# A change to a kernel

A Trainium2 kernel in Tile for eight cores. Each change is traced through the code before it is run; then its result is given, and at the end why.

## The inputs

From the reference program:

~~~python
kernel_name = 'mk_adj_resnorm_d4_adj_r2_f6f165'
~~~

The reference program's inputs, by name, type and shape, before any split over the cores:

~~~text
x: bfloat16 [4096, 128]
adj: bfloat16 [4096, 4096]
L0_gnn_W1: bfloat16 [128, 128]
L0_gnn_f1: bfloat16 [4096]
L0_gnn_W2: bfloat16 [128, 128]
L0_gnn_f2: bfloat16 [4096]
L1_gnn_beta: bfloat16 [1]
L2_gnn_W_msg: bfloat16 [128, 128]
L2_gnn_b_msg: bfloat16 [128]
L2_gnn_W_ih: bfloat16 [384, 128]
L2_gnn_W_hh: bfloat16 [384, 128]
L2_gnn_b_ih: bfloat16 [384]
L2_gnn_b_hh: bfloat16 [384]
L3_gnn_W_self: bfloat16 [128, 128]
L3_gnn_W_neigh: bfloat16 [128, 128]
~~~

## The kernel

This version passes the check below.

~~~python
import concourse.bass as bass
from concourse import mybir
F32 = mybir.dt.float32
BF16 = mybir.dt.bfloat16
ALU = mybir.AluOpType
ACT = mybir.ActivationFunctionType
ENG = mybir.EngineType
ROWS = ("core_a", "core_b", "hbm")
GROUP = [list(range(8))]
EPS = 1e-5
EPS_N = 1e-7 * EPS / (128.0 + 1e-7)
CHUNKS = ((0, 1), (1, 1), (2, 2))
OUTS = ((0, 2), (2, 1), (3, 1))
def input_shard_spec():
    return {
        "adj": (ROWS, None),
        "L0_gnn_f1": (ROWS,),
        "L0_gnn_f2": (ROWS,),
    }
def kernel(tc, ins, outs):
    nc = tc.nc
    x, adj, out = ins["x"], ins["adj"], outs[0]
    V, S, T, G = nc.vector, nc.scalar, nc.tensor, nc.gpsimd
    with (
        tc.sbuf_pool(name="const", bufs=1) as const,
        tc.sbuf_pool(name="work", bufs=2) as work,
        tc.psum_pool(name="accp", bufs=1) as accp,
    ):
        ones = const.tile([128, 128], BF16, name="ones")
        V.memset(ones[:], 1.0)
        ident = const.tile([128, 128], BF16, name="ident")
        G.affine_select(out=ident[:], in_=ones[:], compare_op=ALU.is_equal, fill=0.0, base=0,
                        pattern=[[-1, 128]], channel_multiplier=1)
        epsc = const.tile([128, 1], F32, name="epsc")
        V.memset(epsc[:], EPS)
        mhalf = const.tile([128, 4], F32, name="mhalf")
        V.memset(mhalf[:], -0.5)
        adjn = const.tile([128, 8, 4, 512], BF16, name="adjn")
        xall = const.tile([128, 8, 4, 128], BF16, name="xall")
        adjv = adj[:, :].rearrange("(p t) (r c) -> p r t c", t=4, c=512)
        xv = x[:, :].rearrange("(r p t) d -> p r t d", p=128, t=4)
        w = {}
        def load_w(eng, *ks):
            for k in ks:
                w[k] = const.tile([128, 128], BF16, name=k)
                eng.dma_start(out=w[k][:], in_=ins[k][:, :])
        f1 = const.tile([128, 4], BF16, name="f1")
        def load_adj(r, a=0, b=4):
            nc.sync.dma_start(out=adjn[:, r, a:b, :], in_=adjv[:, r, a:b, :])
        def load_x(r):
            nc.sync.dma_start(out=xall[:, r, :, :], in_=xv[:, r, :, :])
        load_adj(0, 0, 2)
        load_adj(0, 2, 4)
        load_x(0)
        for r in range(1, 8):
            if r == 6:
                nc.sync.dma_start(out=f1[:], in_=ins["L0_gnn_f1"][:].rearrange("(p t) -> p t", t=4))
                load_w(nc.sync, "L0_gnn_W1")
            if r == 7:
                load_x(7)
                load_adj(7, 0, 2)
                load_adj(7, 2, 4)
            else:
                load_adj(r)
                load_x(r)
        load_w(nc.sync, "L0_gnn_W2")
        f2 = const.tile([128, 4], BF16, name="f2")
        nc.sync.dma_start(out=f2[:], in_=ins["L0_gnn_f2"][:].rearrange("(p t) -> p t", t=4))
        beta = const.tile([128, 1], BF16, name="beta")
        nc.sync.dma_start(out=beta[:], in_=ins["L1_gnn_beta"][:].unsqueeze(0).to_broadcast([128, 1]))
        for k in ("L2_gnn_W_ih", "L2_gnn_W_hh"):
            w[k] = const.tile([128, 3, 128], BF16, name=k)
            nc.sync.dma_start(out=w[k][:], in_=ins[k][:, :].rearrange("(g p) d -> p g d", p=128))
        load_w(nc.sync, "L2_gnn_W_msg", "L3_gnn_W_self", "L3_gnn_W_neigh")
        pid = nc.sync.partition_id()
        xloc = const.tile([128, 4, 128], BF16, name="xloc")
        nc.sync.dma_start(out=xloc[:], in_=x[bass.ds(pid * 512, 512), :].rearrange("(p t) d -> p t d", t=4))
        bmsg = const.tile([128, 1], BF16, name="bmsg")
        nc.sync.dma_start(out=bmsg[:], in_=ins["L2_gnn_b_msg"][:].rearrange("(p o) -> p o", o=1))
        bih = const.tile([128, 3], BF16, name="bih")
        nc.sync.dma_start(out=bih[:], in_=ins["L2_gnn_b_ih"][:].rearrange("(g p) -> p g", p=128))
        bhh = const.tile([128, 3], BF16, name="bhh")
        nc.sync.dma_start(out=bhh[:], in_=ins["L2_gnn_b_hh"][:].rearrange("(g p) -> p g", p=128))
        AT = const.tile([128, 8, 4, 512], BF16, name="AT")
        ET = const.tile([128, 8, 4, 512], BF16, name="ET")
        sets = []
        for k in range(3):
            sets.append([const.tile([128, 8, n * 130], BF16, name="g%d_%d" % (k, c)) for c, (_, n) in enumerate(CHUNKS)])
        names = {"s1": 0, "xw2": 1, "s2": 0, "xn": 1, "x1": 2, "x2": 0, "x3": 1, "fin": 2}
        wid = {n: (130 if n in ("x1", "xw2") else 128) for n in names}
        chs = {n: (OUTS if n == "fin" else CHUNKS) for n in names}
        gfull = {n: [sets[s][c] for c in range(3)] for n, s in names.items()}
        gat = {n: [gfull[n][c][:, :, 0:chs[n][c][1] * wid[n]] for c in range(3)] for n in names if n != "fin"}
        mine = {n: [const.tile([128, chs[n][c][1], wid[n]], BF16, name="m_%s%d" % (n, c)) for c in range(3)] for n in names}
        mine["x2"] = [mine["x2"][c][:] for c in range(2)] + [mine["x2"][2][:, k:k + 1, :] for k in range(2)]
        gat["x2"] = gat["x2"][:2] + [gfull["x2"][2][:, :, k * 128:(k + 1) * 128] for k in range(2)]
        gfull["fin"] = [sets[2][2], sets[0][2], sets[0][2]]
        gat["fin"] = [sets[2][2][:, :, 0:256], sets[0][2][:, :, 0:128], sets[0][2][:, :, 128:256]]
        for c in range(3):
            V.memset(mine["x1"][c][:, :, 128:130], 1.0)
            V.memset(mine["xw2"][c][:, :, 128:130], 1.0)
        cc_cm = tc.collective(replica_groups=GROUP, shared_outs=[g[:] for s in sets for g in s], sems=4 * len(names))
        cc = cc_cm.__enter__()
        order = list(names)
        def gather(n, c):
            sem = cc.sems[order.index(n) * 4 + c]
            inc = cc.remote_dma_broadcast_einops(gat[n][c], mine[n][c][:, :, :].rearrange("p t d -> p (t d)"),
                                                 remote_sem=sem, repeat="R p f -> S p R f")
            cc.wait_inc(sem, inc, acquire=[gat[n][c]])
        def xj(n, c, r, tt):
            wd = wid[n]
            return gfull[n][c][:, r, tt * wd:(tt + 1) * wd]
        plan = []
        def at(t, fn, *a):
            plan.append((t, len(plan), fn, a))
        def chain(t, steps):
            for d, fn in steps:
                at(t, fn)
                t += d + 0.2
            return t
        def run():
            for t, _, fn, a in sorted(plan, key=lambda e: e[:2]):
                fn(*a)
        pools = {}
        def open_pool(key, **kw):
            cm = tc.psum_pool(name=key, **kw)
            pools[key] = (cm, cm.__enter__())
        def close_pool(key):
            pools.pop(key)[0].__exit__(None, None, None)
        def bank(shape, dt, name):
            return pools["pp"][1].tile(shape, dt, name=name, tag="pp")
        ms = tc.manual_schedule(engines={ENG.PE, ENG.DVE, ENG.Activation, ENG.Pool})
        ms.__enter__()
        open_pool("pp", bufs=4)
        wtmp = const.tile([128, 4], BF16, name="wtmp")
        S.activation(wtmp[:], ones[:, 0:4], ACT.Exp)
        pwarm = bank([128, 512], F32, "pwarm")
        for k in range(23):
            T.matmul(pwarm[:, 0:128], ones[:], ones[:], start=True, stop=True)
        acc1 = [accp.tile([128, n * 128], F32, name="a%d" % c, tag="a%d" % c) for c, (_, n) in enumerate(CHUNKS)]
        amx = const.tile([128, 4, 512], BF16, name="amx")
        def load_tr(r, h):
            if r == 7 and h == 1:
                for g in range(2):
                    pt = bank([128, 2, 256], BF16, "pt")
                    for t in range(2):
                        for q in range(2):
                            T.transpose(pt[:, q, t * 128:(t + 1) * 128], adjn[:, r, 2 * h + t, 2 * g + q:512:4], ident[:])
                    (V.tensor_copy if g else S.copy)(AT[:, r, 2 * g:2 * g + 2, 256:512], pt[:])
                return
            pt = bank([128, 4, 256], BF16, "pt")
            for t in range(2):
                for q in range(4):
                    T.transpose(pt[:, q, t * 128:(t + 1) * 128], adjn[:, r, 2 * h + t, q:512:4], ident[:])
            o = AT[:, r, :, h * 256:(h + 1) * 256]
            if h == 0:
                V.tensor_copy(o, pt[:])
            else:
                S.copy(o, pt[:])
        def load_max(r):
            if r == 1:
                V.tensor_tensor(amx[:], adjn[:, 0, :, :], adjn[:, 1, :, :], ALU.max)
            elif r > 1:
                V.tensor_tensor(amx[:], amx[:], adjn[:, r, :, :], ALU.max)
        def load_mm(r, gs):
            for g in gs:
                t0, nt = CHUNKS[g]
                for t in range(4):
                    T.matmul(acc1[g][:], xall[:, r, t, :], AT[:, r, t, t0 * 128:(t0 + nt) * 128],
                             start=(r == 0 and t == 0), stop=(r == 7 and t == 3))
        load_tr(0, 0)
        load_tr(0, 1)
        for r in range(1, 7):
            load_tr(r, 0)
            load_tr(r, 1)
            load_max(r)
            load_mm(r - 1, (0, 1, 2))
        load_tr(7, 0)
        load_max(7)
        load_mm(6, (0, 1))
        T1 = 20.0
        MM = 0.066
        def proj_chain(n, wt, c, accs, relu, scale):
            t0, nt = CHUNKS[c]
            h = {}
            def a():
                h["y"] = work.tile([128, nt * 128], BF16, name="yT%d" % c)
                if relu:
                    V.tensor_scalar(h["y"][:], accs[c][:], 0.0, None, ALU.max)
                elif c < 2:
                    S.copy(h["y"][:], accs[c][:])
                else:
                    V.tensor_copy(h["y"][:], accs[c][:])
            def b():
                h["p"] = bank([128, nt, 128], F32, "ps")
                for k in range(nt):
                    T.matmul(h["p"][:, k, :], h["y"][:, k * 128:(k + 1) * 128], wt[:], start=True, stop=True)
            def d():
                if scale is None:
                    V.tensor_copy(mine[n][c][:, :, 0:128], h["p"][:])
                else:
                    V.tensor_tensor(mine[n][c][:, :, 0:128], h["p"][:],
                                    scale[:, t0:t0 + nt].unsqueeze(2).to_broadcast([128, nt, 128]), ALU.mult)
                gather(n, c)
            return [(0.26, a), (0.1, b), (0.26, d)]
        at(T1, load_mm, 7, (0,))
        at(T1 + 0.26, load_mm, 7, (1,))
        at(T1 + 0.52, load_mm, 6, (2,))
        at(T1 + 1.04, load_tr, 7, 1)
        at(T1 + 2.1, load_mm, 7, (2,))
        for c, off in enumerate((0.45, 0.75, 2.8)):
            chain(T1 + off, proj_chain("s1", w["L0_gnn_W1"], c, acc1, False, f1))
        def stage(n, natural, T0, posts, width=128, seeded=None, gaps=(0, 0), planned=False):
            accs = []
            gs = [(t * 128, 128) for t in range(4)] if natural else [(t0 * 128, k * 128) for t0, k in CHUNKS]
            def mm(g, c, r, tt, st, sp):
                if not accs:
                    accs.extend(accp.tile([128, width if natural else wd_], F32, name="a%d" % q, tag="a%d" % q)
                                for q, (_, wd_) in enumerate(gs))
                if seeded and st:
                    seeded(g, accs)
                a = AT[:, r, CHUNKS[c][0] + tt, gs[g][0]:gs[g][0] + gs[g][1]]
                st = st and not seeded
                if natural:
                    T.matmul(accs[g][:], a, gfull[n][c][:, r, tt * wid[n]:tt * wid[n] + width], start=st, stop=sp)
                else:
                    T.matmul(accs[g][:], xj(n, c, r, tt), a, start=st, stop=sp)
            t = T0
            done = []
            for c in range(3):
                if c:
                    t += gaps[c - 1]
                for g in range(len(gs)):
                    nj = 8 * CHUNKS[c][1]
                    for k in range(nj):
                        at(t, mm, g, c, k % 8, k // 8, c == 0 and k == 0, c == 2 and k == nj - 1)
                        t += gs[g][1] / 128 * MM
                    if c == 2:
                        done.append(t)
            for k, td in enumerate(done):
                (put if planned else chain)(td + (0.0 if planned else 0.2), posts(k, accs))
            return t
        def warm(t0, t1, every, pool, tag):
            h = {}
            def go():
                if not h:
                    h["t"] = pool().tile([128, 128], F32, name="wm", tag=tag)
                T.matmul(h["t"][:], ones[:], ones[:], start=True, stop=True)
            t = t0
            while t < t1:
                at(t, go)
                t += every
        am = const.tile([128, 4], BF16, name="am")
        amrow = const.tile([128, 512], BF16, name="amrow")
        bwrow = const.tile([128, 512], BF16, name="bwrow")
        bw = const.tile([128, 4], BF16, name="bw")
        hold = {}
        def spread(key, src, dst):
            def a():
                d = work.tile([128, 4, 128], BF16, name="dg")
                V.tensor_tensor(d[:], ident[:].unsqueeze(1).to_broadcast([128, 4, 128]),
                                src[:].unsqueeze(2).to_broadcast([128, 4, 128]), ALU.mult)
                hold[key] = d
            def b():
                hold[key, 1] = bank([128, 512], F32, "pr")
                T.matmul(hold[key, 1][:], ones[:], hold[key][:].rearrange("p t d -> p (t d)"), start=True, stop=True)
            def c():
                V.tensor_copy(dst[:], hold[key, 1][:])
            return [(0.4, a), (0.5, b), (0.4, c)]
        def rm1():
            V.tensor_tensor(amx[:, :, 0:256], amx[:, :, 0:256], amx[:, :, 256:512], ALU.max)
            V.tensor_tensor(amx[:, :, 0:128], amx[:, :, 0:128], amx[:, :, 128:256], ALU.max)
            V.tensor_reduce(am[:], amx[:, :, 0:128], mybir.AxisListType.X, ALU.max)
        f2f = const.tile([128, 4], F32, name="f2f")
        def bw1():
            V.tensor_copy(f2f[:], f2[:])
            c2 = work.tile([128, 4], F32, name="c2")
            V.tensor_scalar(c2[:], am[:], 1.0, 1e9, ALU.subtract, ALU.mult)
            V.tensor_tensor(c2[:], c2[:], c2[:], ALU.mult)
            b2 = work.tile([128, 3], F32, name="b2")
            V.tensor_copy(b2[:, 0:1], beta[:])
            V.tensor_scalar(b2[:, 1:2], beta[:], b2[:, 0:1], float(2.0 ** 50), ALU.mult, ALU.mult)
            V.tensor_scalar(b2[:, 2:3], beta[:], 1.0 / (128.0 + 1e-7), None, ALU.mult)
            V.tensor_scalar(bw[:], c2[:], b2[:, 1:2], b2[:, 2:3], ALU.is_lt, ALU.mult)
        difs = {}
        def f_dif(r, h, eng):
            d = work.tile([128, 2, 512], BF16, name="dif", bufs=4)
            eng.tensor_tensor(d[:], AT[:, r, 2 * h:2 * h + 2, :], amrow[:].unsqueeze(1).to_broadcast([128, 2, 512]), ALU.subtract)
            difs[r, h] = d
        def f_exp(r, h):
            S.activation(ET[:, r, 2 * h:2 * h + 2, :], difs[r, h][:], ACT.Exp, scale=1e9)
        todo = [(r, h) for h in range(2) for r in range(8)]
        def exps(t, k, eng=V):
            for q in range(k):
                if todo:
                    rh = todo.pop(0)
                    at(t, f_dif, *rh, eng)
                    t += 0.65 if eng is V else 1.9
                    at(t + 0.15, f_exp, *rh)
        wT = const.tile([128, 7, 128], BF16, name="wT")
        brz = const.tile([128, 2], F32, name="brz")
        bmsgf = const.tile([128, 1], F32, name="bmsgf")
        bin_ = const.tile([128, 1], F32, name="bin_")
        bhn = const.tile([128, 1], F32, name="bhn")
        cen = const.tile([128, 128], BF16, name="cen")
        wsi = const.tile([128, 2, 128], BF16, name="wsi")
        w3h = const.tile([128, 384], BF16, name="w3h")
        def gc1():
            pw = bank([128, 8, 128], BF16, "pw")
            T.transpose(pw[:, 0, :], w["L2_gnn_W_msg"][:], ident[:])
            for g in range(3):
                T.transpose(pw[:, 1 + g, :], w["L2_gnn_W_ih"][:, g, :], ident[:])
                T.transpose(pw[:, 4 + g, :], w["L2_gnn_W_hh"][:, g, :], ident[:])
            hold["pw"] = pw
        def gc1v():
            V.tensor_copy(wT[:], hold["pw"][:, 0:7, :])
            V.tensor_scalar(cen[:], ident[:], 1.0 / 128.0, None, ALU.subtract)
            V.tensor_copy(wsi[:, 0, :], w["L3_gnn_W_neigh"][:])
            V.tensor_tensor(wsi[:, 1, :], w["L3_gnn_W_self"][:], ident[:], ALU.add)
        def gc2():
            pc = bank([128, 3, 128], F32, "pc")
            T.matmul(pc[:, 0, :], cen[:], ident[:], start=True, stop=True)
            T.matmul(pc[:, 1, :], cen[:], wsi[:, 0, :], start=True, stop=True)
            T.matmul(pc[:, 2, :], cen[:], wsi[:, 1, :], start=True, stop=True)
            V.tensor_scalar(w3h[:], pc[:].rearrange("p a b -> p (a b)"), 0.5, None, ALU.mult)
            V.tensor_tensor(brz[:], bih[:, 0:2], bhh[:, 0:2], ALU.add)
            V.tensor_scalar(brz[:], brz[:], 0.5, None, ALU.mult)
            V.tensor_copy(bmsgf[:], bmsg[:])
            V.tensor_copy(bin_[:], bih[:, 2:3])
            V.tensor_scalar(bhn[:], bhh[:, 2:3], 0.5, None, ALU.mult)
        rdeg = const.tile([128, 4], F32, name="rdeg")
        T2 = T1 + 3.5
        at(T1 + 3.2, gc1)
        at(T1 + 3.8, rm1)
        chain(T1 + 5.5, spread("am", am, amrow))
        exps(T2 + 4.1, 2)
        T3 = stage("s1", False, T2, lambda c, accs: proj_chain("xw2", w["L0_gnn_W2"], c, accs, True, None))
        exps(T2 + 7.6, 1)
        def post3(t, accs):
            c = min(t, 2)
            def a():
                V.tensor_scalar(mine["s2"][c][:, t - CHUNKS[c][0], :], accs[t][:, 0:128], f2f[:, t:t + 1], None, ALU.mult)
                if t != 2:
                    gather("s2", c)
            def b():
                V.tensor_scalar(rdeg[:, t:t + 1], accs[t][:, 128:129], 1.0, None, ALU.max)
            return [(0.3, a), (0.1, b)]
        at(T3 + 1.2, bw1)
        exps(T3 + 1.6, 2, G)
        exps(T3 + 2.1, 2)
        at(T3 + 3.4, gc1v)
        at(T3 + 4.2, gc2)
        T4 = stage("xw2", True, T3, post3, width=129)
        for q in range(3):
            exps(T4 - 2.8 + 1.06 * q, 1)
        chain(T4 + 0.5, spread("bw", bw, bwrow))
        exps(T4 + 1.0, 2, G)
        at(T4 + 1.0, lambda: V.reciprocal(rdeg[:], rdeg[:]))
        exps(T4 + 2.0, 5)
        qT = const.tile([128, 512], BF16, name="qT")
        def bn(z, key):
            hold[key, "st"] = work.tile([128, 6], F32, name="st", bufs=6)
            V.bn_stats(hold[key, "st"][:], z)
        def aggr(key):
            hold[key] = work.tile([128, 2], F32, name="mv", bufs=8)
            V.bn_aggr(hold[key][:], hold[key, "st"][:])
        def add_eps(o, key, eps):
            V.tensor_scalar(o, hold[key][:, 1:2], float(eps), None, ALU.add)
        def pow_(key, k):
            hold[key, "rs"] = work.tile([128, k], F32, name="rs%d" % k, bufs=6)
            G.tensor_tensor(hold[key, "rs"][:], hold[key, "ve"][:], mhalf[:, 0:k], ALU.pow)
        def ve(key, k):
            hold[key, "ve"] = work.tile([128, k], F32, name="ve%d" % k, bufs=6)
        def norm(o, z, key, r):
            V.tensor_scalar(o, z, hold[key][:, 0:1], r, ALU.subtract, ALU.mult)
        def put(t, steps):
            for o, fn in steps:
                at(t + o, fn)
        def post4(t, accs):
            c = min(t, 2)
            k = t - CHUNKS[c][0]
            key = ("4", t)
            pair = ("4p", t // 2)
            sl = slice(t * 128, (t + 1) * 128)
            h = {}
            def b():
                aggr(key)
                ve(key, 1)
                add_eps(hold[key, "ve"][:], key, EPS_N)
                if t % 2 == 0:
                    ve(pair, 2)
                add_eps(hold[pair, "ve"][:, t % 2:t % 2 + 1], key, EPS)
            def d():
                h["xn"] = work.tile([128, 128], BF16, name="xn")
                norm(h["xn"][:], accs[t][:], key, hold[key, "rs"][:])
            def e():
                if t < 2:
                    h["pt"] = bank([128, 128], BF16, "ptq")
                else:
                    h["pt"] = accp.tile([128, 128], BF16, name="ptq%d" % t, tag="a%d" % (t - 2))
                T.transpose(h["pt"][:], h["xn"][:], ident[:])
            def f():
                S.copy(mine["xn"][c][:, k, :], h["pt"][:])
                if t != 2:
                    gather("xn", c)
            def g():
                V.tensor_tensor(qT[:, sl], h["pt"][:], bwrow[:, sl], ALU.mult)
            def i():
                norm(mine["x1"][c][:, k, 0:128], accs[t][:], key, hold[pair, "rs"][:, t % 2:t % 2 + 1])
                if t != 2:
                    gather("x1", c)
            R = accs
            steps = [(0.2, lambda: bn(accs[t][:], key)), (0.53, b), (0.95, lambda: pow_(key, 1)), (1.65, d), (2.12, e),
                     (2.4, f), (2.45, g)]
            if t % 2:
                steps.append((1.75, lambda: pow_(pair, 2)))
            steps.append((3.6 - 1.06 * (t % 2) + 0.3 * (t % 2), i))
            return steps
        T5 = stage("s2", True, T4, post4, planned=True,
                   seeded=lambda g, accs: T.matmul(accs[g][:], ident[:], xloc[:, g, :], start=True, stop=False))
        att_cm = tc.sbuf_pool(name="att", bufs=3)
        def open_att():
            close_pool("pp")
            open_pool("sps", bufs=2, reuse_waits="tile")
            pools["att"] = (att_cm, att_cm.__enter__())
        oacc = []
        def open_o():
            oacc.extend(accp.tile([128, 129], F32, name="o%d" % t, tag="a%d" % t) for t in range(4))
        units = []
        for half in range(2):
            for c in range(2):
                for r in (0, 4):
                    units.append((half * 256, 2, [(c, r + q, 0) for q in range(4)]))
            if half == 0:
                for r in (0, 2, 4, 6):
                    units.append((0, 2, [(2, r + q // 2, q % 2) for q in range(4)]))
        for t in (2, 3):
            for r in (0, 4):
                units.append((t * 128, 1, [(2, r + q // 2, q % 2) for q in range(8)]))
        nu = len(units)
        Ps = {}
        def scores(k):
            i0, nt, bl = units[k]
            sp = pools["sps"][1].tile([128, len(bl), nt * 128], F32, name="sp", tag="sp")
            for q, (c, r, tt) in enumerate(bl):
                T.matmul(sp[:, q, :], xj("xn", c, r, tt), qT[:, i0:i0 + nt * 128], start=True, stop=True)
            e = pools["att"][1].tile([128, len(bl), nt * 128], BF16, name="e")
            S.activation(e[:], sp[:], ACT.Exp)
            Ps[k] = e
        def mask(k):
            i0, nt, bl = units[k]
            e = Ps[k]
            P = pools["att"][1].tile([128, len(bl), nt * 128], BF16, name="P")
            c, r, _ = bl[0]
            if c < 2:
                V.tensor_tensor(P[:], e[:], ET[:, r:r + 4, c, i0:i0 + nt * 128], ALU.mult)
            else:
                V.tensor_tensor(P[:].rearrange("p (a b) i -> p a b i", b=2), e[:].rearrange("p (a b) i -> p a b i", b=2),
                                ET[:, r:r + len(bl) // 2, 2:4, i0:i0 + nt * 128], ALU.mult)
            Ps[k] = P
        first = [True] * 4
        def pv_mm(k):
            i0, nt, bl = units[k]
            for t in range(i0 // 128, i0 // 128 + nt):
                lastu = max(q for q in range(nu) if units[q][0] <= t * 128 < units[q][0] + units[q][1] * 128)
                o = t * 128 - i0
                for q, (c, r, tt) in enumerate(bl):
                    T.matmul(oacc[t][:], Ps[k][:, q, o:o + 128], gfull["x1"][c][:, r, tt * 130:tt * 130 + 129],
                             start=first[t], stop=(k == lastu and q == len(bl) - 1))
                    first[t] = False
        TA = T5 + 1.2
        UN = 1.06
        tk = lambda k: TA + UN * k
        at(TA - 0.1, open_att)
        at(tk(2) + 0.35, open_o)
        for k in range(nu):
            at(tk(k), scores, k)
            at(tk(k) + 1.75, mask, k)
            at(tk(k) + 2.52, pv_mm, k)
        T6 = tk(nu - 1) + 3.05
        def post5(T0, ts):
            n = len(ts)
            key = ("5", ts[0])
            zs = {}
            def a(t):
                zs[t] = work.tile([128, 128], F32, name="z", bufs=4)
                zs[t, 1] = work.tile([128, 1], F32, name="rz", bufs=4)
                V.reciprocal(zs[t, 1][:], oacc[t][:, 128:129])
            def b(t):
                c = min(t, 2)
                V.scalar_tensor_tensor(zs[t][:], oacc[t][:, 0:128], zs[t, 1][:], mine["x1"][c][:, t - CHUNKS[c][0], 0:128], ALU.mult, ALU.add)
            def d(k):
                if k == 0:
                    ve(key, n)
                add_eps(hold[key, "ve"][:, k:k + 1], ("5", ts[k], 1), EPS)
            def e(k):
                t = ts[k]
                norm(mine["x2"][t][:, 0, :], zs[t][:], ("5", t, 1), hold[key, "rs"][:, k:k + 1])
                gather("x2", t)
            for k, t in enumerate(ts):
                at(T0 + 0.08 * k, a, t)
                at(T0 + 0.25 + 0.3 * k, b, t)
                at(T0 + 0.65 + 0.3 * k, lambda t: bn(zs[t][:], ("5", t, 1)), t)
                at(T0 + 1.0 + 0.3 * k, lambda t: aggr(("5", t, 1)), t)
                at(T0 + 1.2 + 0.3 * k, d, k)
                at(T0 + 2.3 + 0.3 * k, e, k)
            at(T0 + 1.45 + 0.3 * (n - 1), pow_, key, n)
        post5(tk(7) + 3.2, (0, 1))
        post5(tk(13) + 3.2, (2,))
        post5(tk(15) + 3.2, (3,))
        def close_att():
            close_pool("sps")
            open_pool("pp", bufs=4, reuse_waits="tile")
        at(T6, close_att)
        x2T = const.tile([128, 512], BF16, name="x2T")
        hn = const.tile([128, 512], BF16, name="hn")
        def prep6(c):
            t0, nt = CHUNKS[c]
            sl = slice(t0 * 128, (t0 + nt) * 128)
            h = {}
            def a():
                h["pt"] = bank([128, nt * 128], BF16, "pt")
                for k in range(nt):
                    T.transpose(h["pt"][:, k * 128:(k + 1) * 128], mine["x2"][t0 + k][:, 0, :], ident[:])
            def b():
                V.tensor_copy(x2T[:, sl], h["pt"][:])
            def d():
                h["ph"] = bank([128, nt * 128], F32, "ph")
                T.matmul(h["ph"][:], wT[:, 6, :], x2T[:, sl], start=True, stop=True)
            def e():
                S.activation(hn[:, sl], h["ph"][:], ACT.Identity, scale=0.5, bias=bhn[:])
            return [(0.2, a), (0.3, b), (0.2, d), (0.3, e)]
        chain(T6 + 2.2, prep6(0))
        chain(T6 + 2.5, prep6(1))
        chain(T6 + 4.2, prep6(2))
        s3 = const.tile([128, 4, 128], F32, name="s3")
        def post6(c, accs):
            t0, nt = CHUNKS[c]
            n = nt * 128
            sl = slice(t0 * 128, t0 * 128 + n)
            h = {}
            def wt(key, dt):
                h[key] = work.tile([128, n], dt, name="%s%d" % (key, nt))
                return h[key]
            def s0():
                V.tensor_copy(wt("aT", BF16)[:], accs[c][:])
            def s1():
                h["pm"] = bank([128, 2, n], F32, "pm")
                T.matmul(h["pm"][:, 0, :], wT[:, 0, :], h["aT"][:], start=True, stop=True)
                h["rz"] = bank([128, 2, n], F32, "rzp")
                T.matmul(h["rz"][:, 0, :], wT[:, 4, :], x2T[:, sl], start=True, stop=False)
            def s2():
                S.activation(wt("msg", BF16)[:], h["pm"][:, 0, :], ACT.Relu, bias=bmsgf[:])
            def s3_():
                T.matmul(h["rz"][:, 0, :], wT[:, 1, :], h["msg"][:], start=False, stop=True)
                T.matmul(h["rz"][:, 1, :], wT[:, 5, :], x2T[:, sl], start=True, stop=False)
                T.matmul(h["rz"][:, 1, :], wT[:, 2, :], h["msg"][:], start=False, stop=True)
                T.matmul(h["pm"][:, 1, :], wT[:, 3, :], h["msg"][:], start=True, stop=True)
            def s4():
                S.activation(wt("tr", BF16)[:], h["rz"][:, 0, :], ACT.Tanh, bias=brz[:, 0:1], scale=0.5)
            def s4b():
                S.activation(wt("tz", BF16)[:], h["rz"][:, 1, :], ACT.Tanh, bias=brz[:, 1:2], scale=0.5)
            def s5():
                V.scalar_tensor_tensor(wt("u", F32)[:], h["tr"][:], 1.0, hn[:, sl], ALU.add, ALU.mult)
            def s6():
                V.tensor_tensor(h["u"][:], h["u"][:], h["pm"][:, 1, :], ALU.add)
            def s6b():
                V.tensor_scalar(wt("oz", BF16)[:], h["tz"][:], -1.0, 1.0, ALU.mult, ALU.add)
                V.scalar_tensor_tensor(wt("gT", BF16)[:], h["tz"][:], 3.0, x2T[:, sl], ALU.add, ALU.mult)
            def s7():
                S.activation(wt("nT", BF16)[:], h["u"][:], ACT.Tanh, bias=bin_[:])
            def s8():
                V.tensor_tensor(wt("eT", BF16)[:], h["oz"][:], h["nT"][:], ALU.mult)
            def s9():
                h["z3"] = []
                for k in range(nt):
                    z3 = bank([128, 384], F32, "z3")
                    T.matmul(z3[:], h["gT"][:, k * 128:(k + 1) * 128], w3h[:], start=True, stop=False)
                    T.matmul(z3[:], h["eT"][:, k * 128:(k + 1) * 128], w3h[:], start=False, stop=True)
                    h["z3"].append(z3)
            def s10(k):
                bn(h["z3"][k][:, 0:128], ("6", c, k))
            def s10b(k):
                aggr(("6", c, k))
            def s10c(k):
                if k == 0:
                    ve(("6", c), nt)
                add_eps(hold[("6", c), "ve"][:, k:k + 1], ("6", c, k), EPS)
            def s12(k):
                r = hold[("6", c), "rs"][:, k:k + 1]
                V.tensor_scalar(mine["x3"][c][:, k, :], h["z3"][k][:, 128:256], r, None, ALU.mult)
                if k == nt - 1:
                    gather("x3", c)
            def s13(k):
                S.activation(s3[:, t0 + k, :], h["z3"][k][:, 256:384], ACT.Copy, scale=hold[("6", c), "rs"][:, k:k + 1])
            if nt == 1:
                o = (0.2, 0.6, 0.93, 1.38, 1.8, 2.3, 2.25, 2.62, 2.87, 3.0, 3.5, 3.8, 4.2, 4.53, 4.73, 4.95, 5.7, 6.2)
            else:
                o = (0.2, 0.75, 1.1, 1.65, 2.15, 2.55, 2.75, 3.25, 3.6, 3.75, 4.4, 4.85, 5.35, 5.7, 5.9, 6.35, 7.2, 7.9)
            fns = (s0, s1, s2, s3_, s4, s4b, s5, s6, s6b, s7, s8, s9)
            steps = list(zip(o, fns))
            for q, fn in enumerate((s10, s10b, s10c)):
                for k in range(nt):
                    steps.append((o[12 + q] + 0.25 * k, lambda fn=fn, k=k: fn(k)))
            steps.append((o[15], lambda: pow_(("6", c), nt)))
            for k in range(nt):
                steps.append((o[16] + 0.25 * k, lambda k=k: s12(k)))
                steps.append((o[17] + 0.25 * k, lambda k=k: s13(k)))
            return steps
        T7 = stage("x2", False, T6, post6, gaps=(0, 0.3), planned=True)
        outv = out[:, :].rearrange("(r p t) d -> p r t d", p=128, t=4)
        def post7(t, accs):
            c = max(t - 1, 0)
            key = ("7", t)
            h = {}
            def a():
                h["z"] = work.tile([128, 128], F32, name="z", bufs=4)
                V.scalar_tensor_tensor(h["z"][:], accs[t][:], rdeg[:, t:t + 1], s3[:, t, :], ALU.mult, ALU.add)
            def d():
                h["sd"] = work.tile([128, 1], F32, name="sd", bufs=4)
                S.activation(h["sd"][:], hold[key][:, 1:2], ACT.Sqrt, bias=epsc[:])
            def e():
                V.reciprocal(h["sd"][:], h["sd"][:])
            def f():
                norm(mine["fin"][c][:, t - OUTS[c][0], :], h["z"][:], key, h["sd"][:])
                if t:
                    gather("fin", c)
                if t % 2:
                    nc.sync.dma_start(out=outv[:, :, t - 1:t + 1, :],
                                      in_=gfull["fin"][c][:, :, 0:256].rearrange("p r (t d) -> p r t d", d=128))
            return [(0.2, a), (0.6, lambda: bn(h["z"][:], key)), (0.95, lambda: aggr(key)), (1.2, d), (1.6, e), (1.8, f)]
        at(T7 + 9.0, lambda: S.activation(wtmp[:], ones[:, 0:4], ACT.Sqrt))
        warm(T7 + 0.1, T7 + 4.4, 0.13, lambda: accp, "a3")
        stage("x3", True, T7 + 4.5, post7, gaps=(0, 0.5), planned=True)
        run()
        ms.__exit__(None, None, None)
        pools["att"][0].__exit__(None, None, None)
        cc_cm.__exit__(None, None, None)
        close_pool("pp")
~~~

## The check

Each version is built for the chip and then run in the instruction-level simulator with its race detector on. The run must end, and the outputs must be finite and agree with the reference within bounds. A version can fail by a data race, a semaphore race, a deadlock, NaN or inf, wrong values, a read of memory that it has not written, or a refusal by the build. The simulator fills memory that was never written with NaN and refuses most reads of bytes that still belong to an earlier tile. Tile gives a tile its slot at its first write; tiles of one tag take their slots in the order in which the code first writes them, while other ready work may be reordered; a deadlock over slots is found when the kernel is built. The race detector takes semaphore waits and drains, with what follows from them, as order. Queue order serves between TensorE's matmuls and transposes, except in the row-tile case below; on another engine it does not order a compute instruction's write after an earlier compute instruction's read, whatever the distance. It also counts as data races, when nothing orders them, two engines on one PSUM bank and 32-partition quadrant, reads included; two matmuls from different row tiles of one tiling mode into one bank and quadrant; and two Pool instructions in which different Q7 cores both read or both write the same 16 partitions, the cores being counted from each operand's start partition. A wait on an engine's compute instruction covers its earlier compute instructions. Most reads of SBUF or PSUM bytes last written under another tensor's name are refused, padding included.

## Change 1, to the kernel above

~~~diff
--- before.py
+++ after.py
@@ -333,6 +333,7 @@
         at(T1 + 3.2, gc1)
         at(T1 + 3.8, rm1)
         chain(T1 + 5.5, spread("am", am, amrow))
+        exps(T2 + 3.9, 1, G)
         exps(T2 + 4.1, 2)
         T3 = stage("s1", False, T2, lambda c, accs: proj_chain("xw2", w["L0_gnn_W2"], c, accs, True, None))
         exps(T2 + 7.6, 1)
@@ -354,7 +355,7 @@
         for q in range(3):
             exps(T4 - 2.8 + 1.06 * q, 1)
         chain(T4 + 0.5, spread("bw", bw, bwrow))
-        exps(T4 + 1.0, 2, G)
+        exps(T4 + 0.9, 1, G)
         at(T4 + 1.0, lambda: V.reciprocal(rdeg[:], rdeg[:]))
         exps(T4 + 2.0, 5)
         qT = const.tile([128, 512], BF16, name="qT")
@@ -380,16 +381,16 @@
             c = min(t, 2)
             k = t - CHUNKS[c][0]
             key = ("4", t)
-            pair = ("4p", t // 2)
+            pair = ("4p", c)
             sl = slice(t * 128, (t + 1) * 128)
             h = {}
             def b():
                 aggr(key)
                 ve(key, 1)
                 add_eps(hold[key, "ve"][:], key, EPS_N)
-                if t % 2 == 0:
-                    ve(pair, 2)
-                add_eps(hold[pair, "ve"][:, t % 2:t % 2 + 1], key, EPS)
+                if t != 3:
+                    ve(pair, 1 if t < 2 else 2)
+                add_eps(hold[pair, "ve"][:, max(t - 2, 0):max(t - 1, 1)], key, EPS)
             def d():
                 h["xn"] = work.tile([128, 128], BF16, name="xn")
                 norm(h["xn"][:], accs[t][:], key, hold[key, "rs"][:])
@@ -400,22 +401,21 @@
                     h["pt"] = accp.tile([128, 128], BF16, name="ptq%d" % t, tag="a%d" % (t - 2))
                 T.transpose(h["pt"][:], h["xn"][:], ident[:])
             def f():
-                S.copy(mine["xn"][c][:, k, :], h["pt"][:])
+                (S.copy if t < 2 else V.tensor_copy)(mine["xn"][c][:, k, :], h["pt"][:])
                 if t != 2:
                     gather("xn", c)
             def g():
                 V.tensor_tensor(qT[:, sl], h["pt"][:], bwrow[:, sl], ALU.mult)
             def i():
-                norm(mine["x1"][c][:, k, 0:128], accs[t][:], key, hold[pair, "rs"][:, t % 2:t % 2 + 1])
+                norm(mine["x1"][c][:, k, 0:128], accs[t][:], key, hold[pair, "rs"][:, max(t - 2, 0):max(t - 1, 1)])
                 if t != 2:
                     gather("x1", c)
-            R = accs
-            steps = [(0.2, lambda: bn(accs[t][:], key)), (0.53, b), (0.95, lambda: pow_(key, 1)), (1.65, d), (2.12, e),
-                     (2.4, f), (2.45, g)]
-            if t % 2:
-                steps.append((1.75, lambda: pow_(pair, 2)))
-            steps.append((3.6 - 1.06 * (t % 2) + 0.3 * (t % 2), i))
-            return steps
+            o = 1.06 * (t - 3)
+            steps = [(o + 0.2, lambda: bn(accs[t][:], key)), (o + 0.53, b), (o + 0.95, lambda: pow_(key, 1)), (o + 1.65, d),
+                     (o + 2.12, e), (o + 2.4, f), (o + 2.45, g), ((-0.45, 1.3, 3.9, 4.2)[t], i)]
+            if t != 2:
+                steps.append(((-1.65, 0.45, 0, 2.95)[t], lambda: pow_(pair, 2 if t == 3 else 1)))
+            return [(a - o, fn) for a, fn in steps]
         T5 = stage("s2", True, T4, post4, planned=True,
                    seeded=lambda g, accs: T.matmul(accs[g][:], ident[:], xloc[:, g, :], start=True, stop=False))
         att_cm = tc.sbuf_pool(name="att", bufs=3)
@@ -468,7 +468,7 @@
                     T.matmul(oacc[t][:], Ps[k][:, q, o:o + 128], gfull["x1"][c][:, r, tt * 130:tt * 130 + 129],
                              start=first[t], stop=(k == lastu and q == len(bl) - 1))
                     first[t] = False
-        TA = T5 + 1.2
+        TA = T5 + 1.0
         UN = 1.06
         tk = lambda k: TA + UN * k
         at(TA - 0.1, open_att)
~~~

### Trace

1. The diff, hunk by hunk.
- `exps(T2 + 3.9, 1, G)`: one extra subtraction on Pool and its Exp; tag `dif` (4 buffers), reads `AT` and `amrow`, writes `ET`.
- `exps(T4 + 0.9, 1, G)` replaces two Pool units.
- `pair = ("4p", c)`: tiles `ve1`/`rs1` for t=0 and t=1, `ve2`/`rs2` shared by t=2 and t=3, with new column indices.
- `f`: VectorE instead of ScalarE copies `pt` for t=2 and 3.
- `i`: new column index; `R = accs` goes.
- The step list: new times for `i` and for the pair `pow_`.
- `TA = T5 + 1.0`: attention starts 0.2 earlier, along with pool `sps` and `open_o`.

2. Are all 16 `(r, h)` units still produced? `todo` is popped when `exps` is called. The calls ask for 1+2+1+2+2+3+1+5 = 17 and `if todo` stops at 16; before, 2+1+2+2+3+2+5 = 17 also. The last call yields four. All of `ET` is written.

3. Does the new Pool read of `amrow` have its writer ahead of it? `spread("am")` starts at T1+5.5: a at 5.5, b at 6.1, c at 6.8, which is T2+3.3 because T2 = T1+3.5. `V.tensor_copy(dst[:], ...)` is thus traced before T2+3.9, and `AT` is complete by T1+2.1 or so. The operands are all SBUF, legal for Pool, and start at partition 0, so each Q7 core stays on its own 16 partitions.

4. Can `dif` stall on itself? It cannot if the fifth tile has the Exp of one of the four before it ahead of it in the planned order. A VectorE unit has its Exp 0.8 after the subtraction, a Pool unit 2.05 after.
- From T2: subtractions 3.9, 4.1, 4.75, 7.6; Exps 5.95, 4.9, 5.55, 8.4.
- T3 = T2+8.45. Subtractions at T3+1.6 (G), 2.1, 2.75, 3.5 (G), 5.65, 6.71, 7.77; Exps at 3.65, 2.9, 3.55, 5.55, 6.45, 7.51, 8.57. The tile at T3+1.6 takes the slot freed at T2+4.9 or an earlier-named one; the one at 5.65 follows Exp 3.65; 6.71 follows 2.9.
- T4 = T3+8.45. Subtractions T4+0.9 (G), 2.0, 2.65, 3.3, 3.95; Exps 2.95, 2.8, 3.45, 4.1, 4.75. The tile at 3.3 reuses the one with Exp T4+0.12; 3.95 follows 2.95.
No subtraction waits on an Exp traced after it. The last Exp is at T4+4.75, ahead of T5 = T4+8.45 and the first mask.

5. Are the new times in causal order? The stage ends group t at T5+o, with o = 1.06*(t-3): -3.18, -2.12, -1.06, 0. The return subtracts o and `put` adds the group's end, so the times below are relative to T5.
- t=0: b -2.65, key pow -2.23, pair pow -1.65, d -1.53, e -1.06, f -0.78, g -0.73, i -0.45.
- t=1: b -1.59, key pow -1.17, d -0.47, e 0.0, f 0.28, g 0.33, pair pow 0.45, i 1.3.
- t=2: b -0.53, key pow -0.11, d 0.59, e 1.06, f 1.34, g 1.39, i 3.9.
- t=3: b 0.53, key pow 0.95, d 1.65, e 2.12, f 2.4, g 2.45, pair pow 2.95, i 4.2.
Each pair pow follows every b that fills its tile, and each i follows its pow.

6. Is any column of the pair tiles read unwritten? The slice `max(t - 2, 0):max(t - 1, 1)` gives 0:1, 0:1, 0:1, 1:2. For t=2, `ve(pair, 2)` allocates and column 0 is filled; t=3 skips the allocation under the same key `("4p", 2)` and fills column 1. `pow_(pair, 2)` follows at 2.95. The one-wide pairs use `mhalf[:, 0:1]`. Each column is filled before the pow and each `rs` before its read.

7. Do the small tiles outlive their slots? `ve1` is taken by key 0, pair 0, key 1, pair 1, key 2, key 3: exactly 6 buffers, and `rs1` likewise six. The next user is `post5` for t=2, at tk(13)+4.4, far after i at 4.2. `ve2`/`rs2` gain no more than before. No new tag arises, so space does not grow.

8. The PSUM banks `a0`..`a3` have one buffer each. Does an early transpose tile land over `accs` still to be read? `ptq2` (tag a0) is first written at 1.06; the last read of `accs[0]` is i at -0.45. `ptq3` (tag a1) is written at 2.12; i for t=1 reads `accs[1]` at 1.3. Both gaps are in the right order, so a slot wait is met by earlier instructions on VectorE, and that wait also keeps TensorE and VectorE off one bank.

9. `open_o` now comes at tk(2)+0.35 = T5+3.47, ahead of the reads of `accs[2]` and `accs[3]` at 3.9 and 4.2. Is that a stale read? The slot goes over at the first write. pv_mm(0) at 3.52 writes `oacc[0]` and `oacc[1]` only, after the reads of `ptq2` and `ptq3` at 1.39 and 2.45. `oacc[2]` is first written by unit 8 at T5+1.0+8.48+2.52 = T5+12.0. Both reads precede it.

10. Closing `pp` at T5+0.9: is a `bank` tile used later? t=0 and t=1 finish theirs at -0.73 and 0.33; t=2 and 3 use `accp`. `spread("bw")` ends by T4+1.9. The new `sps` waits per tile through `reuse_waits="tile"`.

11. `f` on VectorE reads bf16 PSUM and writes SBUF. The Trainium skill's PSUM page allows VectorE reads of any dtype, so the operand is legal. `mine["xn"][2]` gets both columns at 1.34 and 2.4 and the gather follows at t=3.

12. Does any queue wait for a gather whose sender is behind it? scores(0) at 1.0 needs `xn` c0, sent at -0.78, and `qT[:, 0:256]`, filled at 0.33. scores(2) at 3.12 needs c1, sent at 0.28. scores(4) at 5.24 needs c2, sent at 2.4. pv_mm(0) at 3.52, pv_mm(2) at 5.64 and pv_mm(4) at 7.76 need `x1` chunks sent at -0.45, 1.3 and 4.2. Every send precedes the wait in the same order on all cores, and VectorE's mask(1) at 3.81, ahead of i at 3.9, needs only scores(1). No cycle forms.

13. Could an earlier remote write overrun a reader? `x1` is the first gather into set 2. `xn` goes into set 1, read by the `xw2` stage; a sender needs every core's `s2`, chunk 2 included, which is produced from the end of that stage. Semaphores stay `order.index(n) * 4 + c`, one per gather.

14. No fault was found. The riskiest new accesses are the reads of `accs[2]` and `accs[3]` after the `oacc` tile calls, closed by pv_mm writing only `oacc[0]` and `oacc[1]` until unit 8. Values are the same arithmetic. The forecast is a pass; the residual risk lies in unseen pool and collective internals.

Verdict before the run: it passes the check (chance of passing: 88 in 100).

### Result

The version passed the check.

## Why change 1 passed

A near version deadlocked:

~~~text
concourse.bass_interp.DeadlockException: Deadlock detected!
Tile ptq2_1113 (needed by I-1114, InstMatmult from kernel.py::402) is waiting for a slot of tag 'a0' of pool 'accp' (bufs=1); all of that tag's slots are held by a0_879.
If the tiles on a line above must be live at the same time, raise bufs= for their tag or give some of them another tag.
Core 0, ins I-1115, InstTensorCopy from kernel.py::404 deadlocked waiting for instruction I-1114, InstMatmult from kernel.py::402 to complete in instruction I-1115
Core 0, ins I-1116, InstTensorTensor from kernel.py::408 deadlocked waiting for instruction I-1115, InstTensorCopy from kernel.py::404 to start in instruction I-1116
[cut]
~~~

From that version to this one:

~~~diff
--- before.py
+++ after.py
@@ -382,5 +382,5 @@
             k = t - CHUNKS[c][0]
             key = ("4", t)
-            pair = ("4p", t // 2)
+            pair = ("4p", c)
             sl = slice(t * 128, (t + 1) * 128)
             h = {}
@@ -389,7 +389,7 @@
                 ve(key, 1)
                 add_eps(hold[key, "ve"][:], key, EPS_N)
-                if t % 2 == 0:
-                    ve(pair, 2)
-                add_eps(hold[pair, "ve"][:, t % 2:t % 2 + 1], key, EPS)
+                if t != 3:
+                    ve(pair, 1 if t < 2 else 2)
+                add_eps(hold[pair, "ve"][:, max(t - 2, 0):max(t - 1, 1)], key, EPS)
             def d():
                 h["xn"] = work.tile([128, 128], BF16, name="xn")
@@ -408,12 +408,12 @@
                 V.tensor_tensor(qT[:, sl], h["pt"][:], bwrow[:, sl], ALU.mult)
             def i():
-                norm(mine["x1"][c][:, k, 0:128], accs[t][:], key, hold[pair, "rs"][:, t % 2:t % 2 + 1])
+                norm(mine["x1"][c][:, k, 0:128], accs[t][:], key, hold[pair, "rs"][:, max(t - 2, 0):max(t - 1, 1)])
                 if t != 2:
                     gather("x1", c)
             o = 1.06 * (t - 3)
             steps = [(o + 0.2, lambda: bn(accs[t][:], key)), (o + 0.53, b), (o + 0.95, lambda: pow_(key, 1)), (o + 1.65, d),
-                     (o + 2.12, e), (o + 2.4, f), (o + 2.45, g), ((1.4, 1.9, 3.9, 4.2)[t], i)]
-            if t % 2:
-                steps.append(((0.55, 2.95)[t // 2], lambda: pow_(pair, 2)))
+                     (o + 2.12, e), (o + 2.4, f), (o + 2.45, g), ((-0.45, 1.3, 3.9, 4.2)[t], i)]
+            if t != 2:
+                steps.append(((-1.65, 0.45, 0, 2.95)[t], lambda: pow_(pair, 2 if t == 3 else 1)))
             return [(a - o, fn) for a, fn in steps]
         T5 = stage("s2", True, T4, post4, planned=True,
~~~

The deciding place is PSUM tag `a0`, which has one buffer. `accs[0]` holds it until its last reader, `i` for t=0; then `ptq2` takes it at its first write, the transpose `e` for t=2, planned about 1.06 after T5. The line that keeps this right is `((-0.45, 1.3, 3.9, 4.2)[t], i)`: that read is planned at -0.45.

The near version had `(1.4, 1.9, 3.9, 4.2)`. There VectorE, which `tc.manual_schedule` keeps in planned order, meets `f` for t=2 at 1.34 and `g` at 1.39 before `i` for t=0 at 1.4. `f` needs the transpose, the transpose needs slot `a0`, and the slot needs `i`. The printed lines of the message name all but the links to `i`: `ptq2_1113`, needed by I-1114, waits for the slot held by `a0_879`; I-1115, the copy in `f`, waits for I-1114, and I-1116, `g` by its line 408, waits behind it. That `i` for t=0 stands behind them on VectorE follows from the planned times.

The early `i` also needs its scale early. `pair = ("4p", c)` gives t=0 its own tile, so its `pow_` runs at -1.65, before `b` for t=1 at -1.59; the shared pair of the near version needed both and ran at 0.55.

The rule, one slot freed only after its holder's last use (here the read in `i`), fits the code's `bufs=1` pool and the message.

The trace in hindsight. The forecast was right. Step 8 decided it: `ptq2` at 1.06 after `accs[0]`'s last read at -0.45, and `ptq3` at 2.12 after the read of `accs[1]` at 1.3. 

Recounted and confirmed: 17 requested units against 16 in `todo`; the `dif` times; six `ve1` and six `rs1` tiles; `open_o` at 3.47; `oacc[2]` first written at 12.0. Step 5's 1.06 spacing is 16 × 0.066 = 1.056, which leaves every order unchanged.

The result settles step 14's doubt about pool and collective internals for this check. Step 10 leaned on `reuse_waits="tile"`, whose meaning is not printed. Chip behaviour was not run.

To carry over. When a manually scheduled change moves a tile's last read or its consumer's engine, and a later tile shares its single-buffer tag, check that the last read precedes, on its engine, every instruction that waits for the later tile.
